# A change to a kernel

A Trainium2 kernel in raw Bass. Each change is traced through the code before it is run; then its result is given, and at the end why.

## The inputs

From the reference program:

~~~python
kernel_name = 'mk_sandwich_d1_jaxref_r8_4c7486'
_drawn_inputs = setup_inputs
def setup_inputs(seed: int=0):
    np.random.seed(seed)
    _w = jnp.asarray
    def _L0_attn_setup():
        import jax, jax.numpy as jnp
        import numpy as np
        Bsz, L, D, N = (2, 256, 128, 16)
        LN_EPS = 1e-05
        key = jax.random.key(seed)
        ks = jax.random.split(key, 5)
        A_log = -jnp.broadcast_to(jnp.log(jnp.arange(1, N + 1, dtype=jnp.float32))[None, :], (D, N))
        return {'x': jax.random.normal(ks[0], (Bsz, L, D), jnp.float32), 'W_dt': jax.random.normal(ks[1], (D, D), jnp.float32) * 0.02, 'b_dt': jnp.zeros((D,), jnp.float32), 'W_B': jax.random.normal(ks[2], (N, D), jnp.float32) * 0.02, 'W_C': jax.random.normal(ks[3], (N, D), jnp.float32) * 0.02, 'D_param': jnp.ones((D,), jnp.float32), 'A_log': A_log, 'gamma': jnp.ones((D,), jnp.float32), 'beta': jnp.zeros((D,), jnp.float32)}
    _L0_attn_in = _L0_attn_setup()
    def _L0_ffn_setup():
        import jax, jax.numpy as jnp
        import numpy as np
        B, S, D, H, E = (2, 256, 128, 512, 8)
        TOP_K = 2
        key = jax.random.key(seed)
        ks = jax.random.split(key, 5)
        scale = 0.02
        return {'x': jax.random.normal(ks[0], (B, S, D), dtype=jnp.float32), 'gate_w': jax.random.normal(ks[1], (D, E), dtype=jnp.float32) * scale, 'gate_b': jnp.zeros((E,), dtype=jnp.float32), 'w1': jax.random.normal(ks[2], (E, D, H), dtype=jnp.float32) * scale, 'b1': jnp.zeros((E, H), dtype=jnp.float32), 'w2': jax.random.normal(ks[3], (E, H, D), dtype=jnp.float32) * scale, 'b2': jnp.zeros((E, D), dtype=jnp.float32)}
    _L0_ffn_in = _L0_ffn_setup()
    _d = {'L0_attn_x': _L0_attn_in['x'], 'L0_attn_W_dt': _L0_attn_in['W_dt'], 'L0_attn_b_dt': _L0_attn_in['b_dt'], 'L0_attn_W_B': _L0_attn_in['W_B'], 'L0_attn_W_C': _L0_attn_in['W_C'], 'L0_attn_D_param': _L0_attn_in['D_param'], 'L0_attn_A_log': _L0_attn_in['A_log'], 'L0_attn_gamma': _L0_attn_in['gamma'], 'L0_attn_beta': _L0_attn_in['beta'], 'L0_ffn_gate_w': _L0_ffn_in['gate_w'], 'L0_ffn_gate_b': _L0_ffn_in['gate_b'], 'L0_ffn_w1': _L0_ffn_in['w1'], 'L0_ffn_b1': _L0_ffn_in['b1'], 'L0_ffn_w2': _L0_ffn_in['w2'], 'L0_ffn_b2': _L0_ffn_in['b2']}
    _x0 = _d['L0_attn_x']
    _d['L0_attn_x'] = jax.random.normal(jax.random.fold_in(jax.random.key(seed), 1), (8, 512, 128), dtype=_x0.dtype)
    del _x0
    return _d
def setup_inputs(seed=0):
    import zlib
    import numpy as np
    out = dict(_drawn_inputs(seed))
    spreads = {'L0_attn_b_dt': (0.0, 0.1),
     'L0_attn_D_param': (1.0, 0.2),
     'L0_attn_gamma': (1.0, 0.2),
     'L0_attn_beta': (0.0, 0.1),
     'L0_ffn_gate_b': (0.0, 0.1),
     'L0_ffn_b1': (0.0, 0.1),
     'L0_ffn_b2': (0.0, 0.1)}
    factors = {}
    for name, (base, spread) in spreads.items():
        noise = np.random.default_rng([zlib.crc32(name.encode()), seed]).standard_normal(out[name].shape)
        drawn = base * np.exp(spread * noise) if base else spread * noise
        out[name] = jnp.asarray(drawn.astype(out[name].dtype))
    for name, factor in factors.items():
        out[name] = (out[name] * factor).astype(out[name].dtype)
    return out
~~~

## The kernel

This version passes the check below. Parts that the changes do not touch are left out, as marked.

~~~python
from contextlib import ExitStack
import concourse.bass as bass
from concourse import mybir
F32 = mybir.dt.float32
F32R = mybir.dt.float32r
BF16 = mybir.dt.bfloat16
I32 = mybir.dt.int32
U32 = mybir.dt.uint32
ALU = mybir.AluOpType
ACT = mybir.ActivationFunctionType
AX = mybir.AxisListType
P = 128
EPS = 1e-5
SEQS, T, D, N = 8, 512, 128, 16
E, HID, TOPK = 8, 512, 2
# ... lines 16 to 27 left out
ALL_TILES = TILE0[-1]
# ... lines 29 to 34 left out
SUMMED = 2
# ... lines 36 to 47 left out
NHT = 3
OUTS = 2
NO = 3
NW = 5
PARTS = 2
PART = E // PARTS
TOP_LINKS, SECOND_LINKS, START_LINKS, SLOT_LINKS = 8, 6, 9, 4
def cut(size):
    return [(g, TILE0[g] + j, min(size, n - j)) for g, n in enumerate(TILES) for j in range(0, n, size)]
LOADS = cut(BATCH)
STORES = cut(OUTS)
LOAD_OF = {q + j: m for m, (_, q, n) in enumerate(LOADS) for j in range(n)}
FIRST_SENT = min(m for m, (g, _, _) in enumerate(LOADS) if g == SENT)
SENT_STORES = [m for m, (g, _, _) in enumerate(STORES) if g == SENT]
STORE_OF = {q + j: m for m, (_, q, n) in enumerate(STORES) for j in range(n)}
END = SEQS * PAIRS
COST = {
    "stats": 1.3, "shift_all": 0.3, "gx": 0.72, "drive": 0.62, "scan": 1.16, "y_stats": 1.3, "x1": 2.45, "y_shift": 0.2,
    "gate_max": 0.5, "softmax": 2.0, "second": 2.05, "starts": 2.4, "slots": 1.8, "mix": 3.4,
    "mix_shift": 0.4,
    "scales_all": 0.9, "norm": 1.6, "norm_u": 1.6, "skip_copy": 0.6, "channels": 0.7, "rows": 0.62, "spread": 0.4, "softplus": 2.7,
    "decay": 0.65, "y_scale": 0.6, "x1_scale": 1.4, "x2": 1.6, "gate_copy": 0.6, "gate_exp": 0.35,
    "mix_scale": 0.6, "result": 1.6, "tile_copy": 0.6, "tile_relu": 0.62, "tile_keep": 0.4,
    "turn": 0.46, "turn_u": 0.46, "states": 0.9, "delta": 0.9, "reduce": 0.9, "gate_turn": 0.46, "gate_logits": 0.9,
    "count": 0.5, "tile_turn": 0.46, "tile_pick": 0.05, "tile_up": 0.94, "tile_down": 0.94,
# ... lines 73 to 79 stand in the diff
MOVES = {"weights_2": 7.2, "clear": 4.0, "rows_out": 0.15, "spread": 2.65, "b_spread": 1.4, "w1_in": 3.6, "w1_out": 3.6, "b2_in": 0.3, "tile_weights": 0.85, "tile_load": 1.0,
         "store": 0.5, "scatter": 0.3, "gather": 0.3, "tile_store": 0.5, "tile_send": 0.3, "yg_load": 1.0}
HOP = 0.18
URGENCY = {
    "weights_2": 19.5, "clear": 5, "stats": 25, "scales_all": 4, "shift_all": 13, "norm": 25.5, "norm_first": 11.5,
    "turn": 21.5, "channels": 12, "states": 10, "rows": 12, "rows_out": 0, "delta": 5.5, "delta_first": 21.5,
    "softplus": 3, "gx": 7.5, "norm_u": 16.5, "turn_u": 25, "skip_copy": 22.5, "spread": 14.5, "b_spread": 9.5,
    "drive": 23.5, "decay": 5.5, "scan": 20.5, "weigh": 16, "reduce": 26.5, "y_stats": 13, "y_scale": 18, "x1": 5.5,
    "x1_scale": 25, "y_shift": 6.5, "x2": 13.5, "gate_turn": 22, "gate_copy": 1, "gate_logits": 3.5, "gate_max": 14,
    "gate_exp": 13.5, "softmax": 8, "second": 20.5, "count": 9, "starts": 14.5, "slots": 6.5, "scatter": 15.5,
    "id_shift": 14.5, "id_set": 28, "tile_ids": 7, "tile_load": 27, "tile_turn": 26.5, "tile_copy": 28,
    "w1_in": 0, "w1_mul": 17, "w1_copy": 17, "w1_out": 18, "b2_in": 19, "tile_weights": 12.5, "tile_pick": 7, "tile_up": 45.5, "tile_relu": 36, "tile_down": 12, "tile_keep": 4, "tile_sum": 4,
    "tile_send": 0, "tile_store": 12.5, "yg_load": 29.5, "gather": 22.5,
    "mix": 25, "mix_scale": 20.5, "mix_shift": 7, "result": 26, "add": 0, "store": 2.5, "dt_add": 7.5,
    "dt_first": 5,
}
WARM, WARM_UP, HEAD_WARM, TURN_WARM = 0.26, 16.0, 14, 2
BUSY_UNTIL = {"DVE": 6.1, "ACT": 6.4, "PE": 7.0, "POOL": 2.7, "SP": 8.5}
PAIR_READS = ("gx", "softmax", "second", "starts", "slots", "y_shift")
POOL_READS = ("weigh", "dt_add")
ROW_DMA, ROW_GAP = ("scatter", "gather", "tile_send"), 1.3
ON = {
    "DVE": "norm_first dt_first stats shift_all gx drive scan y_stats x1 gate_max softmax second starts slots y_shift mix mix_shift add tile_sum tile_ids id_shift",
    "ACT": "id_set scales_all norm norm_u skip_copy channels rows softplus decay y_scale x1_scale x2 gate_copy gate_exp "
           "mix_scale result tile_copy tile_relu tile_keep w1_copy",
    "PE": "turn turn_u states delta delta_first reduce gate_turn gate_logits count tile_turn tile_pick tile_up tile_down w1_mul",
    "POOL": "dt_add weigh scatter gather tile_send",
    "SP": "weights_2 clear rows_out b_spread spread w1_in w1_out b2_in tile_weights tile_load tile_store yg_load store",
}
ENGINE = {kind: engine for engine, kinds in ON.items() for kind in kinds.split()}
def cost(key):
# ... lines 111 to 116 stand in the diff
        todo[kind, i, part] = (URGENCY[kind], [a for a in after if a in todo or a[1] >= 0])
    def scan_of(n):
        return ("scan", n, 1)
    def dt_of(b):
        return ("dt_add" if b else "dt_first", b, 0)
    def before(n, h, far):
        return (2 * n + h - far) // 2, (2 * n + h - far) % 2
    at("weights_2", 0, 0, scan_of(2 * PAIRS), *(("clear", i, 0) for i in range(SETS)))
    for i in range(SETS):
        at("clear", i, 0, scan_of(4 + 4 * i))
    for i in range(PARTS):
        at("w1_in", i, 0, scan_of(W1_FROM))
        for e in range(PART * i, PART * (i + 1)):
# ... lines 130 to 136 stand in the diff
    at("shift_all", 0, 0, ("scales_all", 0, 0))
    for b in range(SEQS):
        n0 = PAIRS * b
        due = scan_of(n0 - PAIRS)
        if b:
            at("norm", b, 0, ("shift_all", 0, 0), due)
        else:
            at("norm_first", 0, 0)
        at("turn", b, 0, ("norm" if b else "norm_first", b, 0))
        at("channels", b, 0, ("turn", b, 0), ("gx", b - 2, 0))
        at("states", b, 0, ("channels", b, 0))
        at("rows", b, 0, ("states", b, 0), ("rows_out", b - 2, 0))
        at("rows_out", b, 0, ("rows", b, 0), ("b_spread", n0 - PAIRS - 1, 0), ("spread", b - 2, NC - 1))
        if b:
            at("delta", b, 0, ("rows", b, 0))
        else:
            at("delta_first", 0, 0, ("states", 0, 0))
        at("softplus", b, 0, ("delta" if b else "delta_first", b, 0), *([dt_of(b - 1)] if b else []))
        at(*dt_of(b), ("softplus", b, 0), ("decay", n0 - PAIRS - 1, 1))
        at("gx", b, 0, dt_of(b), ("drive", n0 - 1, 1))
        at("norm_u", b, 0, ("turn_u", b - 1, 0), ("softplus", b, 0))
        at("turn_u", b, 0, ("norm_u", b, 0), ("reduce", n0 - PAIRS - 1, 0))
        at("skip_copy", b, 0, ("turn_u", b, 0), ("reduce", n0 - PAIRS - 1, 0))
        for q in range(NC):
            at("spread", b, q, ("rows_out", b, 0), ("weigh", n0 - PAIRS + 2 * q + 1, 0))
        for n in range(n0, n0 + PAIRS):
# ... lines 163 to 168 left out
            at("reduce", n, 0, ("weigh", n, 0), ("skip_copy", b, 0), ("x1", b - 1, 0))
        at("y_stats", b, 0, ("reduce", n0 + PAIRS - 1, 0))
        at("y_scale", b, 0, ("y_stats", b, 0))
        at("x1", b, 0, ("y_scale", b, 0))
        at("x1_scale", b, 0, ("x1", b, 0))
# ... lines 174 to 179 left out
    at("y_shift", 0, 0, ("x1", SEQS - 1, 0))
    for g in range(len(GROUPS)):
        at("softmax", g, 0, *(("gate_exp", b, 0) for b in range(FIRST[g], LAST[g] + 1)))
        at("second", g, 0, ("softmax", g, 0))
        at("count", g, 0, ("second", g, 0))
        at("starts", g, 0, ("count", g, 0))
        at("slots", g, 0, ("starts", g, 0))
        for b in range(FIRST[g], LAST[g] + 1):
            for r in range(TOPK * K):
                at("scatter", b, r, ("slots", g, 0), ("clear", g % SETS, 0),
                   *([("id_shift" if r >= K else "id_set", b, 0)] if g == SENT else []),
                   *(("tile_load", m, 0) for m, (gg, _, _) in enumerate(LOADS) if gg == g - SETS))
            if g == SENT:
                at("id_set", b, 0, *(("scatter", b - NX2, r) for r in range(TOPK * K)))
                at("id_shift", b, 0, *(("scatter", b, r) for r in range(K)))
        for m, (gg, q, n) in enumerate(LOADS):
            if gg == g:
                if g == SENT:
                    at("tile_ids", m, 0, ("tile_load", m, 0))
                at("tile_load", m, 0, ("tile_turn", m - NB, 0), *([("tile_ids", m - NB, 0)] if LOADS[m - NB][0] == SENT else []),
                   *(("scatter", b, r) for b in range(FIRST[g], LAST[g] + 1) for r in range(TOPK * K)))
                at("tile_turn", m, 0, ("tile_load", m, 0), ("tile_copy", m - 1, 0))
                at("tile_copy", m, 0, ("tile_turn", m, 0),
                   *([("tile_up", LOADS[m - NB][1] + LOADS[m - NB][2] - 1, 0)] if m >= NB else []))
        for q in range(TILE0[g], TILE0[g + 1]):
            at("tile_weights", q, 0, ("slots", g, 0), ("tile_relu", q - NW, 0), ("w1_out", PARTS - 1, 0))
            at("tile_pick", q, 0, ("slots", g, 0), ("tile_turn", LOAD_OF[q], 0), ("tile_up", q - 1, 0))
            at("tile_up", q, 0, ("tile_copy", LOAD_OF[q], 0), ("tile_weights", q, 0), ("tile_up", q - 1, 0),
# ... lines 208 to 214 stand in the diff
                    ("tile_store", m - NO, 0)]
                at(keep_of(m), m, 0, ("tile_down", q, 0), *kept)
                if g == SENT:
                    for j in range(STORES[m][2]):
                        at("tile_send", STORES[m][1] + j, 0, (keep_of(m), m, 0), ("tile_ids", LOAD_OF[STORES[m][1] + j], 0))
                else:
                    at("tile_store", m, 0, (keep_of(m), m, 0))
        for b in range(FIRST[g], LAST[g] + 1):
            if g == SENT:
                at("yg_load", b, 0, ("weigh", END - 1, 0), *(("tile_send", q, 0) for q in range(TILE0[g], TILE0[g + 1])))
            for r in range(TOPK * K if g != SENT else 0):
                at("gather", b, r, *([("weigh", END - 1, 0)] if b >= NYG else []),
                   *(("tile_store", m, 0) for m, (gg, _, _) in enumerate(STORES) if gg == g))
            at("mix", b, 0, ("store", b - NMIX, 0), ("slots", len(GROUPS) - 1, 0),
               *([("yg_load", b, 0)] if g == SENT else (("gather", b, r) for r in range(TOPK * K))))
            at("mix_scale", b, 0, ("mix", b, 0))
            at("mix_shift", b, 0, ("mix_scale", b, 0), ("y_shift", 0, 0))
            at("result", b, 0, ("mix_shift", b, 0))
            at("add", b, 0, ("result", b, 0))
            at("store", b, 0, ("add", b, 0))
    return todo
MISC_USE = {"turn": "channels", "states": "rows", "delta": "softplus", "turn_u": "skip_copy", "gate_turn": "gate_copy",
            "gate_logits": "gate_max", "count": "starts", "tile_turn": "tile_copy", "w1_mul": "w1_copy"}
# ... lines 238 to 241 left out
        last = max(time for time, kind, i, _ in steps if kind == "scan") + COST["scan"]
        alone = 1 + max(i for time, kind, i, _ in steps if kind == "tile_up" and time < last)
    return planned(alone), alone
def paced(steps):
    scans = max(time for time, kind, _, _ in steps if kind == "scan")
    outs = sorted(time + COST[kind] for time, kind, _, _ in steps if kind == "tile_down")
    return {(kind, b, r): sum(out < time for out in outs) for time, kind, b, r in steps if kind in ROW_DMA and time > scans}
def pairs_ended(steps):
    last = None
# ... lines 251 to 257 left out
def planned(alone):
    todo = tasks(alone)
    left = {key: len(set(after)) for key, (_, after) in todo.items()}
    opens = {}
    for key, (_, after) in todo.items():
        for a in set(after):
# ... lines 264 to 281 left out
    scans_left = SEQS * N
# ... lines 283 to 295 left out
    while any(ready.values()):
        best = None
        for engine, keys in ready.items():
# ... lines 299 to 310 left out
        while WARM_UP < free["PE"] < best[0] and scans_left and (y_open or not tiles_begun):
# ... lines 312 to 314 left out
        now, engine = best
# ... lines 316 to 333 left out
        tiles_left -= key[0] == "tile_down"
        tiles_begun += key[0] == "tile_down"
# ... lines 336 to 352 left out
def program(nc, x, w_dt_t, w_bc_t, b_dt, d_param, a_log, gamma, beta, gate_rows, gate_row, w1_rows, w1_row, w2, b2, out):
# ... lines 354 to 360 left out
    with ExitStack() as ctx:
        def sb(name, shape, dt=F32):
            return ctx.enter_context(nc.sbuf_tensor(name, shape, dt))
        def bank(name, n=1):
# ... lines 365 to 367 left out
        before = sb("before", [P, P])
# ... lines 369 to 380 left out
        b2_s = sb("b2_s", [3, E * D], BF16)
        ones_b = sb("ones_b", [3, P], BF16)
        b2_rep = sb("b2_rep", [P, E * D])
        w2_f = sb("w2_f", [P, E * HC * D])
        none = sb("none", [P, P], BF16)
        x1 = sb("x1", [P, SEQS * K, D])
        st = sb("st", [P, SEQS, K, 6])
        mv = sb("mv", [P, SEQS, K, 2])
        lv = sb("lv", [P, 2, SEQS, K])
        rs = sb("rs", [P, 2, SEQS, K])
        nb_x = sb("nb_x", [P, 2, SEQS, K])
# ... lines 392 to 405 left out
        mv_y = sb("mv_y", [P, SEQS, K, 2])
        lv_y = sb("lv_y", [P, K])
        rs_y = sb("rs_y", [P, SEQS, K])
        shift = sb("shift", [P, SEQS * K])
# ... lines 410 to 445 left out
        pos = sb("pos", [P, TOPK, SEQS * K], U32)
        weight = sb("weight", [P, TOPK, SEQS * K])
        past = sb("past", [1, TM, E])
        exp_f = sb("exp_f", [1, TM])
        expert = sb("expert", [1, ALL_TILES], I32)
# ... lines 451 to 453 left out
        hid_t = sb("hid_t", [P, NHT, HID])
        ot = sb("ot", [P, NO, OUTS * D])
# ... lines 456 to 476 left out
        y_ps = bank("y_ps")
        misc = bank("misc")
        out_ps = bank("out_ps")
        hid_ps = [bank(f"hid_ps{i}") for i in range(NHID)]
        names = """pool_set dve_set small small_w small_a w2_in decay_exp decay_set zero_set stats moments logs scales
            x_shift normed normed_u turned_u skip_ready turned xa_ready rows_ps rows_ready z_ps sp_read sp_abs sp_exp sp_log
            dt_ready gx_ready decayed driven scanned weighed reduced y_stats y_mom y_log y_scale
            x1_ready x1_stats x1_mom x1_log x1_scale x1_shift x2_ready x2_turned x2_copied logits_ps logits_ready
            gate_less b2_parts b2_left b2_in minus_set w1_ps w1_set w1_out route_less route_max route_exp top_chain second_chain mask_ready prefix_ready start_chain prefix_used
            slot_chain routed mix_half mix_ready mix_stats mix_mom mix_log
            mix_scale shift_half mix_shift result_ready out_ready tile_turned tile_ready tile_hid hid_t_ready
            tile_out tile_copied clear_set y_shifted id_ready id_shifted dst_ready b2_spread""".split()
        s = {n: ctx.enter_context(nc.semaphore(n)) for n in names}
        x_loaded = [ctx.enter_context(nc.semaphore(f"x_loaded{i}")) for i in range(SEQS)]
# ... lines 491 to 493 left out
        scattered = [ctx.enter_context(nc.semaphore(f"scattered{i}")) for i in range(NX2)]
        gathered = [ctx.enter_context(nc.semaphore(f"gathered{i}")) for i in range(SEQS)]
        w1_loaded = [ctx.enter_context(nc.semaphore(f"w1_loaded{i}")) for i in range(PARTS)]
        w_loaded = [ctx.enter_context(nc.semaphore(f"w_loaded{i}")) for i in range(NW)]
        tile_loaded = [ctx.enter_context(nc.semaphore(f"tile_loaded{i}")) for i in range(NB)]
        sent = [ctx.enter_context(nc.semaphore(f"sent{i}")) for i in range(NO)]
        stored = [ctx.enter_context(nc.semaphore(f"stored{i}")) for i in range(NO)]
        written = [ctx.enter_context(nc.semaphore(f"written{i}")) for i in range(NMIX)]
        zeroed = [ctx.enter_context(nc.semaphore(f"zeroed{i}")) for i in range(SETS)]
        steps, alone = order()
        pace = paced(steps)
        pairs = pairs_ended(steps)
        def after(eng, sem, n):
            if n > 0:
                eng.wait_ge(sem, n)
        def chain(eng, sem, per, index):
            n = [0]
            def link(ins):
                n[0] += 1
                ins.then_inc(sem, 1)
                eng.wait_ge(sem, per * index + n[0])
            return link
        def hidden(q):
            if q < alone:
# ... lines 518 to 523 stand in the diff
                    parts[kind](i, part)
        def yg(b):
            if b < NYG:
                return yg_first[:, b]
            i = b - NYG
            return c_rep[:].rearrange("p q n t -> p (q n t)")[:, i * TOPK * T:(i + 1) * TOPK * T].rearrange("p (r d) -> p r d", d=D)
        def blank():
            return w2_f[:, 0:TM * (D + 1)]
        def w1_part(i):
            held = (w_tile[:, 0:PART].rearrange("p e h -> p (e h)"), yg_first[:].rearrange("p b r d -> p (b r d)"))[i]
            return held.rearrange("p (e h) -> p e h", e=PART)
        def x2_sent(eng, b):
            after(eng, scattered[b % NX2], 16 * TOPK * K * (b // NX2 + 1))
        def tiles_sent(o, last):
            return sum(STORES[m][2] for m in SENT_STORES if m % NO == o and m <= last)
        def out_free(eng, m):
            if m in SENT_STORES:
                eng.wait_ge(sent[m % NO], 16 * tiles_sent(m % NO, m))
            else:
                eng.wait_ge(stored[m % NO], 16 * (m // NO + 1))
        def loads_done(eng, g):
            last = max(m for m, (gg, _, _) in enumerate(LOADS) if gg == g)
            for i in range(NB):
                eng.wait_ge(tile_loaded[i], 16 * ((last - i) // NB + 1))
        def group_stored(eng, g):
            last = max(m for m, (gg, _, _) in enumerate(STORES) if gg == g)
            for o in range(NO):
                after(eng, stored[o], 16 * ((last - o) // NO + 1))
        block = ctx.enter_context(nc.Block())
        @block.sync
        def _(sp):
            def weights_2(_, __):
# ... lines 556 to 569 left out
            def b_spread(n, _):
# ... lines 571 to 573 left out
                after(sp, s["driven"], 2 * (n - NBR + 1))
# ... lines 575 to 577 left out
            def spread(b, q):
                if q == 0:
                    sp.wait_ge(rows_stored[b % 2], 16 * (b // 2 + 1))
                after(sp, s["weighed"], PAIRS * (b - 1) + 2 * (q + 1))
# ... lines 582 to 589 left out
            def b2_in(_, __):
                sp.wait_ge(s["b2_parts"], 3)
                for i in range(3):
                    sp.dma_start(b2_s[i:i + 1, :].rearrange("p (e d) -> p e d", e=E), b2_part[:, i, :]).then_inc(s["b2_in"], 16)
            def tile_weights(q, _):
# ... lines 595 to 599 left out
                e = sp.value_load(expert[0:1, q:q + 1], min_val=0, max_val=E - 1)
                after(sp, s["hid_t_ready"], q - NW + 1)
                sp.dma_start(w_tile[:, q % NW], w1_dram[bass.ds(e, 1)].rearrange("e p c -> (e p) c")).then_inc(
                    w_loaded[q % NW], 16)
            def tile_load(m, _):
# ... lines 605 to 608 left out
                after(sp, s["tile_turned"], m - NB + 1)
# ... lines 610 to 614 left out
            def tile_store(m, _):
                g, q, n = STORES[m]
                sp.wait_ge(s["tile_copied"], m + 1)
                j = q - TILE0[g]
                sp.dma_start(slots_out[g][j * P:(j + n) * P, :].rearrange("(j p) d -> p j d", p=P),
                             ot[:, m % NO, 0:n * D].rearrange("p (j d) -> p j d", d=D)).then_inc(stored[m % NO], 16)
            def yg_load(b, _):
                for o in range(NO):
                    sp.wait_ge(sent[o], 16 * tiles_sent(o, len(STORES)))
# ... lines 624 to 628 left out
            def store(b, _):
                sp.wait_ge(s["out_ready"], b + 1)
                sp.dma_start(x_out[b], mix[:, b % NMIX]).then_inc(written[b % NMIX], 16)
            sp.dma_start(x1[:, 0:K], x_in[0]).then_inc(x_loaded[0], 16)
            for dst, src in ((w_bc[:], w_bc_t), (w_dt[:], w_dt_t)):
                sp.dma_start(dst, src).then_inc(s["small_w"], 16)
            for b in range(1, SEQS):
                sp.dma_start(x1[:, K * b:K * (b + 1)], x_in[b]).then_inc(x_loaded[b], 16)
            sp.dma_start(b2_rep[:], b2.rearrange("e d -> (e d)")[None, :].to_broadcast([P, E * D])).then_inc(s["b2_spread"], 16)
# ... lines 638 to 640 left out
            walk(dict(weights_2=weights_2, clear=clear, rows_out=rows_out, b_spread=b_spread, spread=spread,
                      w1_in=w1_in, w1_out=w1_out, b2_in=b2_in, tile_weights=tile_weights,
                      tile_load=tile_load, tile_store=tile_store, yg_load=yg_load, store=store))
            for i in range(NMIX):
                sp.wait_ge(written[i], 16 * (SEQS // NMIX))
        @block.gpsimd
        def _(pool):
# ... lines 648 to 661 left out
            def dt_add(b, _):
                pairs_done("dt_add", b)
                pool.wait_ge(s["sp_log"], b + 1)
                after(pool, s["decayed"], N * (b - 1))
                after(pool, s["gx_ready"], b - 1)
                nc.gpsimd.tensor_tensor(dt[:, b % 2], sp_l[:], sp_r[:], ALU.add).then_inc(s["dt_ready"], 1)
            def weigh(n, _):
# ... lines 669 to 673 left out
                after(pool, s["reduced"], n - NCH + 1)
# ... lines 675 to 679 left out
                    pool.wait_ge(s["tile_out"], pace[kind, b, r])
            def scatter(b, r):
# ... lines 682 to 690 left out
                nc.gpsimd.indirect_dma_start(
                    out=slots_in[g % SETS], out_offset=bass.IndirectOffsetOnAxis(pos[:, r // K, K * b + r % K:K * b + r % K + 1], 0),
                    in_=x2[:, b % NX2, r % K, 0:D + 1], in_offset=None).then_inc(scattered[b % NX2], 16)
            def gather(b, r):
# ... lines 695 to 700 left out
                nc.gpsimd.indirect_dma_start(
                    out=yg(b)[:, r, :], out_offset=None, in_=slots_out[g],
                    in_offset=bass.IndirectOffsetOnAxis(pos[:, r // K, K * b + r % K:K * b + r % K + 1], 0)
                ).then_inc(gathered[b], 16)
            def tile_send(q, _):
                m = STORE_OF[q]
                pool.wait_ge(s["tile_copied"], m + 1)
                pool.wait_ge(s["dst_ready"], LOAD_OF[q] - FIRST_SENT + 1)
                j, i = q - STORES[m][1], q - TILE0[SENT]
                nc.gpsimd.indirect_dma_start(
                    out=yg_dram, out_offset=bass.IndirectOffsetOnAxis(dst[:, i:i + 1], 0),
                    in_=ot[:, m % NO, j * D:(j + 1) * D], in_offset=None).then_inc(sent[m % NO], 16)
# ... lines 713 to 741 left out
        def _(act):
# ... lines 743 to 755 left out
            def norm(b, _):
                act.wait_ge(s["x_shift"], 2)
                after(act, s["turned"], b - 1)
                for k in range(K):
                    last = nc.scalar.activation(xn[:, b % 2, k], x1[:, K * b + k], ACT.Identity, bias=nb_x[:, 1, b, k:k + 1],
                                                scale=rs[:, 1, b, k:k + 1])
                last.then_inc(s["normed"], 1)
            def norm_u(b, _):
                after(act, s["turned_u"], b)
                for k in range(K):
                    last = nc.scalar.activation(xu[:, k], x1[:, K * b + k], ACT.Identity, bias=nb_x[:, 0, b, k:k + 1],
                                                scale=rs[:, 0, b, k:k + 1])
                last.then_inc(s["normed_u"], 1)
            def skip_copy(b, _):
                act.wait_ge(s["turned_u"], b + 1)
                after(act, s["reduced"], PAIRS * (b - 2) + 1)
                nc.scalar.activation(u_t[:, b % 2], misc[:], ACT.Identity, scale=skip[:, 0:1]).then_inc(s["skip_ready"], 1)
            def channels(b, _):
                act.wait_ge(s["turned"], b + 1)
                after(act, s["gx_ready"], b - 1)
                nc.scalar.activation(xa[:, b % 2], misc[:], ACT.Identity, bias=bet[:, 0:1],
                                     scale=gam[:, 0:1]).then_inc(s["xa_ready"], 1)
            def rows_copy(b, _):
                act.wait_ge(s["rows_ps"], b + 1)
                after(act, rows_stored[b % 2], 16 * (b // 2))
                nc.scalar.activation(rows[:, b % 2], misc[0:2 * N, :], ACT.Copy).then_inc(s["rows_ready"], 1)
            def softplus(b, _):
                act.wait_ge(s["z_ps"], b + 1)
                after(act, s["dt_ready"], b)
# ... lines 785 to 791 left out
            def decay_(n, h):
# ... lines 793 to 798 left out
                after(act, s["scanned"], i - NA + 1)
# ... lines 800 to 804 left out
            def x1_scale(b, _):
                act.wait_ge(s["x1_mom"], b + 1)
                nc.scalar.activation(lv_1[:], mv_1[:, :, 1], ACT.Ln, bias=eps[:, 0:1])
                nc.scalar.activation(nm_1[:], mv_1[:, :, 0], ACT.Copy, scale=-1.0).then_inc(s["x1_log"], 1)
# ... lines 809 to 814 left out
            def x2_norm(b, _):
# ... lines 816 to 818 left out
                for k in range(K):
                    last = nc.scalar.activation(x2[:, b % NX2, k, 0:D - 1], x1[:, K * b + k, 0:D - 1], ACT.Identity, bias=nb_1[:, k:k + 1],
                                                scale=rs_1[:, k:k + 1])
                last.then_inc(s["x2_ready"], 1)
            def id_set(b, _):
# ... lines 824 to 826 left out
                nc.scalar.activation(x2[:, b % NX2, :, D], id_i[:, K * (b - FIRST[SENT]):K * (b - FIRST[SENT] + 1)],
                                     ACT.Copy).then_inc(s["id_ready"], 1)
            def gate_copy(b, _):
                act.wait_ge(s["x2_turned"], b + 1)
                after(act, s["logits_ps"], b)
                nc.scalar.activation(x2_t[:], misc[:], ACT.Copy).then_inc(s["x2_copied"], 1)
            def gate_exp(b, _):
                act.wait_ge(s["route_less"], b + 1)
                at = K * (b - FIRST[GROUP_OF[b]])
                nc.scalar.activation(r_exp[:, at:at + K], logit[:], ACT.Exp).then_inc(s["route_exp"], 1)
            def w1_copy(e, _):
                act.wait_ge(s["w1_ps"], e + 1)
                nc.scalar.activation(w1_part(e // PART)[:, e % PART], misc[:], ACT.Copy).then_inc(s["w1_set"], 1)
            def tile_copy(m, _):
                g, q, n = LOADS[m]
                act.wait_ge(s["tile_turned"], m + 1)
                if m >= NB:
                    act.wait_ge(s["tile_hid"], LOADS[m - NB][1] + LOADS[m - NB][2])
                nc.scalar.activation(xt_t[:, m % NB, 0:n * P], misc[:, 0:n * P], ACT.Copy).then_inc(s["tile_ready"], 1)
            def tile_relu(q, _):
                act.wait_ge(s["tile_hid"], q + 1)
                after(act, s["tile_out"], q - NHT + 1)
                nc.scalar.activation(hid_t[:, q % NHT], hidden(q)[:], ACT.Relu).then_inc(s["hid_t_ready"], 1)
            def tile_keep(m, _):
                g, q, n = STORES[m]
# ... lines 852 to 858 stand in the diff
            def result(b, _):
                act.wait_ge(s["mix_shift"], b + 1)
                for k in range(K):
                    last = nc.scalar.activation(mix[:, b % NMIX, k], mix[:, b % NMIX, k], ACT.Identity, bias=nb_f[:, b % NMIX, k:k + 1],
                                                scale=rs_m[:, b % NMIX, k:k + 1])
                last.then_inc(s["result_ready"], 1)
            act.preload_act_table_set("natural_log_exp_and_others")
            for dst, src in ((gam[:], gamma[:, None]), (bet[:], beta[:, None]), (decay[:], a_log), (bdt[:], b_dt[:, None]),
                             (skip[:], d_param[:, None])):
                act.dma_start(dst, src).then_inc(s["small_a"], 16)
            act.wait_ge(s["dve_set"], 1)
            scales(0, 1, 1)
            act.wait_ge(s["small_a"], 16 * 5)
            nc.scalar.activation(decay[:], decay[:], ACT.Exp).then_inc(s["decay_exp"], 1)
            walk(dict(scales_all=lambda _, __: scales(1, SEQS, 2), norm=norm, norm_u=norm_u, skip_copy=skip_copy, channels=channels, rows=rows_copy,
                      softplus=softplus, decay=decay_, y_scale=y_scale, x1_scale=x1_scale, x2=x2_norm,
                      gate_copy=gate_copy, id_set=id_set, gate_exp=gate_exp, tile_copy=tile_copy,
                      tile_relu=tile_relu, tile_keep=tile_keep, w1_copy=w1_copy, mix_scale=mix_scale, result=result))
        @block.vector
        def _(dve):
            def moments(src, st_, mv_, st_sem, mv_sem, n):
                for k in range(K):
                    last = nc.vector.bn_stats(out=st_[:, k, :], in_=src(k))
                last.then_inc(st_sem, 1)
# ... lines 883 to 886 left out
            def stats(b, _):
                dve.wait_ge(x_loaded[b], 16)
                moments(lambda k: x1[:, K * b + k, :], st[:, b], mv[:, b], s["stats"], s["moments"], b + 1)
# ... lines 890 to 895 left out
            def gx(b, _):
                if b == 0:
                    dve.wait_ge(s["sp_log"], 1)
                    nc.vector.tensor_tensor(dt[:, 0], sp_l[:], sp_r[:], ALU.add).then_inc(s["dt_ready"], 1)
                dve.wait_ge(s["dt_ready"], b + 1)
                after(dve, s["driven"], N * b)
                nc.vector.tensor_tensor(gx_ps[:], dt[:, b % 2], xa[:, b % 2], ALU.mult).then_inc(s["gx_ready"], 1)
            def drive(n, h):
# ... lines 904 to 909 left out
                after(dve, s["scanned"], i - NU + 1)
                nc.vector.tensor_tensor(u_ps[i % NU][:], b_rep[:, n % NBR, h], gx_ps[:], ALU.mult).then_inc(s["driven"], 1)
            def scan(n, h):
# ... lines 913 to 915 left out
                if h == 0:
                    after(dve, s["weighed"], n - NH + 1)
                nc.vector.tensor_tensor_scan(hs[:, n % NH, h * T:(h + 1) * T], ab[:, i % NA], u_ps[i % NU][:], 0.0, ALU.mult,
                                             ALU.add).then_inc(s["scanned"], 1)
            def y_stats(b, _):
                dve.wait_ge(s["reduced"], PAIRS * (b + 1))
                moments(lambda k: y_ps[:, k * P:(k + 1) * P], st_y, mv_y[:, b], s["y_stats"], s["y_mom"], b + 1)
            def x1_sum(b, _):
                dve.wait_ge(s["y_scale"], b + 1)
                for k in range(K):
                    last = nc.vector.scalar_tensor_tensor(out=x1[:, K * b + k], in0=y_ps[:, k * P:(k + 1) * P], scalar=rs_y[:, b, k:k + 1],
                                                          in1=x1[:, K * b + k], op0=ALU.mult, op1=ALU.add)
                last.then_inc(s["x1_ready"], 1)
                dve.wait_ge(s["x1_ready"], b + 1)
                moments(lambda k: x1[:, K * b + k, :], st_1, mv_1, s["x1_stats"], s["x1_mom"], b + 1)
            def gate_max(b, _):
                dve.wait_ge(s["logits_ps"], b + 1)
                after(dve, s["route_exp"], b)
# ... lines 934 to 939 left out
            def top(link, c, p, kk):
                link(nc.vector.tensor_reduce(best[:, c, 0:kk], p[:, 0:kk], AX.X, ALU.max))
                link(nc.vector.tensor_tensor(eq[:, 0:kk], p[:, 0:kk], over_experts(best[:, c], kk), ALU.is_equal))
                link(nc.vector.scalar_tensor_tensor(out=cand[:, 0:kk], in0=eq[:, 0:kk], scalar=-float(E), in1=iota_e[:, 0:kk],
                                                    op0=ALU.mult, op1=ALU.add))
                link(nc.vector.tensor_reduce(pick[:, 0:kk], cand[:, 0:kk], AX.X, ALU.min))
            def softmax(g, _):
# ... lines 947 to 949 left out
                link(nc.vector.tensor_reduce(r_sum[:, 0:kk], r_exp[:, 0:kk], AX.X, ALU.add))
# ... lines 951 to 954 left out
            def second(g, _):
                kk = K * GROUPS[g]
                link = chain(dve, s["second_chain"], SECOND_LINKS, g)
                link(nc.vector.scalar_tensor_tensor(out=prob_2[:, 0:kk], in0=hot[:, 0, 0:kk], scalar=-2.0, in1=prob[:, 0:kk],
                                                    op0=ALU.mult, op1=ALU.add))
                top(link, 1, prob_2, kk)
                link(nc.vector.tensor_tensor(hot[:, 1, 0:kk], cand[:, 0:kk], over_experts(pick, kk), ALU.is_equal))
                nc.vector.tensor_tensor(mask[:, 0:kk], hot[:, 0, 0:kk], hot[:, 1, 0:kk], ALU.add).then_inc(s["mask_ready"], 1)
            def starts(g, _):
# ... lines 964 to 969 left out
                link(nc.vector.tensor_tensor_scan(run[:, 0:E * kk], restart[GROUPS[g]][:].rearrange("p e k -> p (e k)"),
                                                  tot[:, 0:E * kk], 0.0, ALU.mult, ALU.add))
                link(nc.vector.tensor_scalar(cnt_i[:], by_expert(run)[:, :, kk - 1], float(P - 1), None, ALU.add))
                link(nc.vector.tensor_scalar(til_i[:], cnt_i[:], 7, None, ALU.logical_shift_right))
                link(nc.vector.tensor_copy(til[:], til_i[:]))
                link(nc.vector.tensor_tensor_scan(end[:], ones[:, 0:E], til[:], 0.0, ALU.mult, ALU.add))
                link(nc.vector.tensor_tensor(beg[:], end[:], til[:], ALU.subtract))
                link(nc.vector.scalar_tensor_tensor(out=by_expert(pos_a), in0=beg[:, :, None].to_broadcast([P, E, kk]),
                                                    scalar=float(P), in1=by_expert(run), op0=ALU.mult, op1=ALU.add))
                link(nc.vector.tensor_tensor(pos_b[:, 0:E * kk], pos_a[:, 0:E * kk], tot[:, 0:E * kk], ALU.subtract))
                nc.vector.tensor_tensor(pos_e[:, 0:kk], misc[:, 0:kk * E].rearrange("p (k e) -> p k e", k=kk),
                                        pos_b[:, 0:E * kk].rearrange("p (e k) -> p k e", e=E),
                                        ALU.add).then_inc(s["prefix_used"], 1)
            def slots(g, _):
# ... lines 984 to 991 left out
                link(nc.vector.tensor_reduce(pos_f[:, :, 0:kk], pos_h[:, :, 0:kk], AX.X, ALU.add))
# ... lines 993 to 995 left out
                link(nc.vector.tensor_reduce(exp_f[:, 0:nt], past[:, 0:nt], AX.X, ALU.add))
                nc.vector.tensor_scalar(expert[:, TILE0[g]:TILE0[g + 1]], exp_f[:, 0:nt], float(E - 1), None,
                                        ALU.min).then_inc(s["routed"], 1)
            def mix_sum(b, _):
                dve.wait_ge(gathered[b], 16 * (TOPK if GROUP_OF[b] == SENT else TOPK * K))
                after(dve, written[b % NMIX], 16 * (b // NMIX))
# ... lines 1002 to 1005 left out
                for k in range(K):
                    last = nc.vector.scalar_tensor_tensor(out=mix[:, b % NMIX, k], in0=yg(b)[:, K + k],
                                                          scalar=weight[:, 1, K * b + k:K * b + k + 1],
                                                          in1=mix[:, b % NMIX, k], op0=ALU.mult, op1=ALU.add)
                last.then_inc(s["mix_ready"], 1)
                dve.wait_ge(s["mix_ready"], b + 1)
                moments(lambda k: mix[:, b % NMIX, k, :], st_m, mv_m[:, b % NMIX], s["mix_stats"], s["mix_mom"], b + 1)
            def y_shift(_, __):
                nc.vector.scalar_tensor_tensor(out=shift[:].rearrange("p (b k) -> p b k", b=SEQS), in0=mv_y[:, :, :, 0], scalar=-1.0,
                                               in1=rs_y[:], op0=ALU.mult, op1=ALU.mult).then_inc(s["y_shifted"], 1)
            def mix_shift(b, _):
                if b == 0:
                    dve.wait_ge(s["y_shifted"], 1)
                dve.wait_ge(s["mix_scale"], b + 1)
                nc.vector.scalar_tensor_tensor(out=nb_m[:, b % NMIX], in0=mv_m[:, b % NMIX, :, 0], scalar=-1.0, in1=rs_m[:, b % NMIX],
                                               op0=ALU.mult, op1=ALU.mult).then_inc(s["shift_half"], 1)
                dve.wait_ge(s["shift_half"], b + 1)
                nc.vector.tensor_tensor(nb_f[:, b % NMIX], nb_m[:, b % NMIX], shift[:, K * b:K * (b + 1)], ALU.add).then_inc(s["mix_shift"], 1)
            def add(b, _):
                dve.wait_ge(s["result_ready"], b + 1)
                nc.vector.tensor_tensor(mix[:, b % NMIX], mix[:, b % NMIX], x1[:, K * b:K * (b + 1), :],
                                        ALU.add).then_inc(s["out_ready"], 1)
            def ids(b):
                return x2[:, b % NX2, :, D]
            def id_shift(b, _):
                dve.wait_ge(scattered[b % NX2], 16 * (TOPK * K * (b // NX2) + K))
                nc.vector.tensor_scalar(ids(b), ids(b), float(SENT_ROWS), None, ALU.add).then_inc(s["id_shifted"], 1)
            def tile_sum(m, _):
                g, q, n = STORES[m]
# ... lines 1035 to 1047 stand in the diff
                dve.wait_ge(tile_loaded[m % NB], 16 * (m // NB + 1))
                i = q - TILE0[g]
                nc.vector.tensor_tensor(dst[:, i:i + n], xt[:, m % NB, 0:n, D], spare[:, i:i + n], ALU.min).then_inc(s["dst_ready"], 1)
            nc.vector.memset(eps[:, 0:1], EPS)
            nc.vector.memset(eps[:, 1:2], EPS * EPS)
            nc.vector.memset(none[:], 0.0).then_inc(s["zero_set"], 1)
            nc.vector.memset(x2[:, :, :, D], NOWHERE)
            nc.vector.memset(x2[:, :, :, D - 1], 1.0)
            nc.vector.memset(ones_b[:], 1.0)
            nc.vector.memset(ones[:], 1.0).then_inc(s["dve_set"], 1)
            stats(0, 0)
            shift_x(0, 1, 1)
            dve.wait_ge(s["x_shift"], 1)
            for k in range(K):
                last = nc.vector.tensor_scalar(xn[:, 0, k], x1[:, k], rs[:, 1, 0, k:k + 1], nb_x[:, 1, 0, k:k + 1], ALU.mult, ALU.add)
            last.then_inc(s["normed"], 1)
            for r in restart.values():
                nc.vector.memset(r[:], 1.0)
            dve.wait_ge(s["decay_exp"], 1)
            nc.vector.tensor_scalar(decay[:], decay[:], -1.0, None, ALU.mult).then_inc(s["decay_set"], 1)
            dve.wait_ge(s["decay_set"], 1)
            for r in restart.values():
                nc.vector.memset(r[:, :, 0], 0.0)
            dve.wait_ge(s["pool_set"], 2)
# ... lines 1072 to 1074 left out
            walk(dict(stats=stats, shift_all=lambda _, __: shift_x(1, SEQS, 2),
                      gx=gx, drive=drive, scan=scan, y_stats=y_stats, x1=x1_sum, gate_max=gate_max, y_shift=y_shift,
                      softmax=softmax, second=second, starts=starts, slots=slots, mix=mix_sum,
                      mix_shift=mix_shift, add=add, tile_sum=tile_sum, tile_ids=tile_ids, id_shift=id_shift))
        @block.tensor
        def _(pe):
# ... lines 1081 to 1113 left out
            def reduce(n, _):
                b, r = n // PAIRS, n % PAIRS
                if r == 0:
                    after(pe, s["x1_ready"], b)
                    nc.tensor.matmul(y_ps[:], none[0:1], none[0:1, 0:1].to_broadcast([1, T]), start=True, stop=False)
                    pe.wait_ge(s["skip_ready"], b + 1)
                    for k in range(K):
                        nc.tensor.matmul(y_ps[:, k * P:(k + 1) * P], u_t[:, b % 2, k * P:(k + 1) * P], ident[:], start=False,
                                         stop=False, is_transpose=True)
                pe.wait_ge(s["weighed"], n + 1)
                for h in range(2):
                    for k in range(K):
                        last = nc.tensor.matmul(y_ps[:, k * P:(k + 1) * P], ch[:, n % NCH, h * T + k * P:h * T + (k + 1) * P],
# ... lines 1127 to 1169 left out
            def warm(_, y_open):
                nc.tensor.matmul(y_ps[:] if y_open else out_ps[:], none[:], none[:, 0:1].to_broadcast([P, T]),
                                 start=not y_open, stop=not y_open)
            picked = {}
            def tile_pick(q, _):
                g = max(g for g in range(len(GROUPS)) if TILE0[g] <= q)
                if q == TILE0[g]:
                    pe.wait_ge(s["routed"], g + 1)
                    pe.wait_ge(s["w2_in"], 16)
                    pe.wait_ge(s["b2_in"], 16 * 3)
                picked[q] = pe.value_load(expert[0:1, q:q + 1], min_val=0, max_val=E - 1)
            def tile_up(q, _):
                m = LOAD_OF[q]
                j = q - LOADS[m][1]
                if j == 0:
                    pe.wait_ge(s["tile_ready"], m + 1)
                pe.wait_ge(w_loaded[q % NW], 16 * (q // NW + 1))
                if q >= alone:
                    pe.wait_ge(s["scanned"], 2 * END)
                after(pe, s["hid_t_ready"], q - (NLATE + NHID if q >= alone else NHID) + 1)
                for c in range(HC):
                    last = nc.tensor.matmul(hidden(q)[:, c * P:(c + 1) * P], w_tile[:, q % NW, c * P:(c + 1) * P],
                                            xt_t[:, m % NB, j * P:(j + 1) * P], start=True, stop=True)
                last.then_inc(s["tile_hid"], 1)
            def tile_down(q, _):
# ... lines 1195 to 1208 stand in the diff
            for i in range(HEAD_WARM):
                warm(i, 0)
            pe.wait_ge(s["pool_set"], 2)
            turn_x(0, 0)
            for i in range(TURN_WARM):
                warm(i, 0)
            pe.wait_ge(s["small_w"], 16 * 2)
            walk(dict(turn=lambda b, r: turn_x(b, r) if b else None, delta_first=delta, turn_u=turn_u, states=states, delta=delta, reduce=reduce,
                      gate_turn=gate_turn, gate_logits=gate_logits, count=count,
                      warm=warm, w1_mul=w1_mul, tile_turn=tile_turn, tile_pick=tile_pick, tile_up=tile_up, tile_down=tile_down))
def kernel(**inputs):
    import numpy as np
    import concourse.bacc as bacc
    from concourse.bass_utils import run_bass_kernel_spmd
    a = {k: np.asarray(v) for k, v in inputs.items()}
    arrays = {
        "x": a["L0_attn_x"],
        "w_dt_t": a["L0_attn_W_dt"].T,
        "w_bc_t": np.concatenate([a["L0_attn_W_B"], a["L0_attn_W_C"]]).T,
        "b_dt": a["L0_attn_b_dt"],
        "d_param": a["L0_attn_D_param"],
        "a_log": a["L0_attn_A_log"],
        "gamma": a["L0_attn_gamma"],
        "beta": a["L0_attn_beta"],
# ... lines 1233 to 1242 left out
    out = nc.dram_tensor("out", (SEQS, T, D), F32, kind="ExternalOutput").ap()
# ... lines 1244 to 1246 left out
~~~

## The check

Each version is built for the chip and then run in the instruction-level simulator with its race detector on. The run must end, and the outputs must be finite and agree with the reference within bounds. A version can fail by a data race, a semaphore race, a deadlock, NaN or inf, wrong values, a read of memory that it has not written, or a refusal by the build. The simulator fills memory that was never written with NaN and refuses most reads of bytes that still belong to an earlier tile. The race detector takes semaphore waits and drains, with what follows from them, as order. Queue order serves between TensorE's matmuls and transposes, except in the row-tile case below; on another engine it does not order a compute instruction's write after an earlier compute instruction's read, whatever the distance. It also counts as data races, when nothing orders them, two engines on one PSUM bank and 32-partition quadrant, reads included; two matmuls from different row tiles of one tiling mode into one bank and quadrant; and two Pool instructions in which different Q7 cores both read or both write the same 16 partitions, the cores being counted from each operand's start partition. A wait on an engine's compute instruction covers its earlier compute instructions. Most reads of SBUF or PSUM bytes last written under another tensor's name are refused, padding included.

## Change 1, to the kernel above

~~~diff
--- before.py
+++ after.py
@@ -73,7 +73,7 @@
     "dt_add": 1.3, "norm_first": 0.9, "delta_first": 0.5, "dt_first": 0.65, "weigh": 2.4, "scatter": 1.27, "gather": 1.27, "add": 0.7,
     "weights_2": 0.4, "clear": 0.4, "rows_out": 0.4, "b_spread": 0.4, "w1_in": 0.4, "w1_mul": 1.9, "w1_copy": 0.65, "w1_out": 0.4, "b2_in": 1.2, "tile_weights": 0.7, "tile_load": 0.4, "tile_store": 0.4,
     "tile_send": 1.27, "yg_load": 0.8, "tile_ids": 0.2, "id_shift": 0.2, "id_set": 0.3,
-    "store": 0.4, "tile_sum": 0.6,
+    "store": 0.4, "tile_sum": 1.1,
 }
 BIAS_COST = 0.25
 LANDING = 2.4
@@ -111,6 +111,9 @@
     return COST[key[0]] + (BIAS_COST if key[0] == "tile_down" and key[1] < TILE0[SUMMED] else 0.0)
 def keep_of(m):
     return "tile_sum" if STORES[m][0] >= SUMMED else "tile_keep"
+def two_banks(m):
+    return STORES[m][0] >= SUMMED
+FIRST_LATE = min(m for m in range(len(STORES)) if two_banks(m))
 def tasks(alone):
     todo = {}
     def at(kind, i, part, *after):
@@ -130,7 +133,7 @@
             at("w1_mul", e, 0, ("w1_in", i, 0), ("w1_copy", e - 1, 0))
             at("w1_copy", e, 0, ("w1_mul", e, 0))
         at("w1_out", i, 0, ("w1_copy", PART * (i + 1) - 1, 0))
-    at("b2_in", 0, 0)
+    at("b2_in", 0, 0, scan_of(4))
     for b in range(1, SEQS):
         at("stats", b, 0)
     at("scales_all", 0, 0, *(("stats", b, 0) for b in range(1, SEQS)))
@@ -208,7 +211,7 @@
                *((("tile_relu", q - NLATE - NHID, 0), scan_of(END - 1)) if q >= alone else (("tile_relu", q - NHID, 0),)))
             at("tile_relu", q, 0, ("tile_up", q, 0), ("tile_down", q - NHT, 0))
             m = STORE_OF[q]
-            at("tile_down", q, 0, ("tile_relu", q, 0), ("tile_pick", q, 0), ("b2_in", 0, 0), (keep_of(m - 1), m - 1, 0), ("weights_2", 0, 0),
+            at("tile_down", q, 0, ("tile_relu", q, 0), ("tile_pick", q, 0), ("b2_in", 0, 0), *([(keep_of(m - 2), m - 2, 0), ("x1", SEQS - 1, 0)] if two_banks(m) else [(keep_of(m - 1), m - 1, 0)]), ("weights_2", 0, 0),
                ("tile_down", q - 1, 0))
             if q == STORES[m][1] + STORES[m][2] - 1:
                 kept = [("tile_send", STORES[m - NO][1] + j, 0) for j in range(STORES[m - NO][2])] if m - NO in SENT_STORES else [
@@ -518,6 +521,8 @@
                 return hid_ps[q % NHID]
             free = u_ps + [gx_ps] + [hid_ps[(alone + i) % NHID] for i in range(NHID)]
             return free[(q - alone) % len(free)]
+        def out_bank(m):
+            return y_ps if two_banks(m) and m % 2 == FIRST_LATE % 2 else out_ps
         def walk(parts):
             for _, kind, i, part in steps:
                 if kind in parts:
@@ -852,7 +857,7 @@
                 act.wait_ge(s["tile_out"], q + n)
                 if m >= NO:
                     out_free(act, m - NO)
-                nc.scalar.activation(ot[:, m % NO, 0:n * D], out_ps[:, 0:n * D], ACT.Copy).then_inc(s["tile_copied"], 1)
+                nc.scalar.activation(ot[:, m % NO, 0:n * D], out_bank(m)[:, 0:n * D], ACT.Copy).then_inc(s["tile_copied"], 1)
             def mix_scale(b, _):
                 act.wait_ge(s["mix_mom"], b + 1)
                 rsqrt(mv_m[:, b % NMIX, :, 1], lv_m[:, b % NMIX], rs_m[:, b % NMIX], s["mix_log"], s["mix_scale"], b + 1)
@@ -1035,13 +1040,13 @@
                 if q == TILE0[g]:
                     dve.wait_ge(s["routed"], g + 1)
                     dve.wait_ge(s["b2_spread"], 16)
+                e_of = [dve.value_load(expert[0:1, q + j:q + j + 1], min_val=0, max_val=E - 1) for j in range(n)]
                 dve.wait_ge(s["tile_out"], q + n)
                 if m >= NO:
                     out_free(dve, m - NO)
                 for j in range(n):
-                    e = dve.value_load(expert[0:1, q + j:q + j + 1], min_val=0, max_val=E - 1)
-                    last = nc.vector.tensor_tensor(ot[:, m % NO, j * D:(j + 1) * D], out_ps[:, j * D:(j + 1) * D],
-                                                   b2_rep[:, bass.ds(e * D, D)], ALU.add)
+                    last = nc.vector.tensor_tensor(ot[:, m % NO, j * D:(j + 1) * D], out_bank(m)[:, j * D:(j + 1) * D],
+                                                   b2_rep[:, bass.ds(e_of[j] * D, D)], ALU.add)
                 last.then_inc(s["tile_copied"], 1)
             def tile_ids(m, _):
                 g, q, n = LOADS[m]
@@ -1195,14 +1200,16 @@
                 m = STORE_OF[q]
                 j = q - STORES[m][1]
                 if j == 0:
-                    after(pe, s["tile_copied"], m)
+                    after(pe, s["tile_copied"], m - 1 if two_banks(m) else m)
+                    if two_banks(m):
+                        pe.wait_ge(s["x1_ready"], SEQS)
                 e = picked.pop(q)
                 biased = STORES[m][0] < SUMMED
                 if biased:
-                    nc.tensor.matmul(out_ps[:, j * D:(j + 1) * D], ones_b[:], b2_s[:, bass.ds(e * D, D)], start=True, stop=False)
+                    nc.tensor.matmul(out_bank(m)[:, j * D:(j + 1) * D], ones_b[:], b2_s[:, bass.ds(e * D, D)], start=True, stop=False)
                 pe.wait_ge(s["hid_t_ready"], q + 1)
                 for c in range(HC):
-                    last = nc.tensor.matmul(out_ps[:, j * D:(j + 1) * D], hid_t[:, q % NHT, c * P:(c + 1) * P],
+                    last = nc.tensor.matmul(out_bank(m)[:, j * D:(j + 1) * D], hid_t[:, q % NHT, c * P:(c + 1) * P],
                                             w2_f[:, bass.ds(e * HC * D + c * D, D)], start=(c == 0 and not biased), stop=(c == HC - 1))
                 last.then_inc(s["tile_out"], 1)
             pe.wait_ge(s["zero_set"], 1)
~~~

### Trace

**Step 1. Hunks, in order.**
- `COST["tile_sum"]` goes from 0.6 to 1.1. It feeds the planner only, so it can reorder queues.
- `two_banks(m)` is true for stores of groups at or above `SUMMED` = 2. `FIRST_LATE` is the first such store, called f below.
- `b2_in` now has the planner dependency `scan_of(4)`. It touches `b2_s` and semaphore `b2_in`.
- `tile_down` planner edges for late stores: keep of m-2 plus `("x1", 7, 0)`, instead of keep of m-1.
- `out_bank(m)` gives `y_ps` for f, f+2, ... and `out_ps` otherwise.
- `tile_keep` and `tile_sum` read `out_bank(m)`. In `tile_sum` the `expert` loads move ahead of the `tile_out` wait.
- `tile_down` writes `out_bank(m)`, waits `tile_copied` at m-1 for late stores, and waits `x1_ready` at 8.

**Step 2. `b2_in`.** Could a PE wait now precede the load? PE waits `s["b2_in"]` at 48 in `tile_pick` at the first tile of each group. That pick depends on `slots`, which needs whole sequences with `PAIRS` pairs each. `scan_of(4)` is pair 4, inside the early scans. The three DMAs still give 48, and `b2_parts` is still awaited. The SP queue merely issues them later, after something that does not need them. No cycle appears.

**Step 3. Moved `expert` loads.** Who writes `expert[0:1, q+j]`? `slots` does, on DVE, with `routed` incremented. At `q == TILE0[g]` the wait `dve.wait_ge(s["routed"], g + 1)` stands before the new line, and later stores of the group follow it on the same queue. With n = 2, two values are live at once; with n = 1, one. `e_of[j] * D` covers columns up to 7*128+127 = 1023 of `b2_rep`, which has 1024. This closes.

**Step 4. `y_ps` taken over from the reductions.** Its users are PE (`reduce`, `warm`) and DVE (`y_stats`, `x1_sum`). The last read is `x1_sum(7)`, which increments `x1_ready` on its final k; PE waits `s["x1_ready"]` at `SEQS` = 8. That instruction follows the stats reads on DVE, so they are covered. PE's own earlier writes finish in program order. `warm` is planned only while `scans_left`, and x1(7) follows all scans, so no warm matmul lands in `y_ps` later. The `out_ps` form needs `not tiles_begun`. This bank handover is sound.

**Step 5. Accumulation bits.** Late stores have `biased` false, so c = 0 carries `start=True`. For j = 1 that start clears the bank's bits, while j = 0 is already complete and its data stays. Columns 0:256 of fp32 fit in one bank. DVE reading one PSUM operand and one SBUF operand is legal.

**Step 6. Middle late stores.** Take m = f+3, in `out_ps`. The wait is `tile_copied` ≥ f+2, meaning copies 0..f+1 if counts arrive in order. Copy f+1 was the previous reader of `out_ps`. Copies f, f+1, f+2 are all DVE, hence one ordered incrementer. For m = f+2 in `y_ps`, the wait is f+1, which covers copy f. The last store works alike. `ot` has three slots, guarded by `out_free(dve, m - NO)`.

**Step 7. The boundary at f.** `tile_copied` has two incrementers: ACT's `tile_keep` for stores up to f-1, DVE's `tile_sum` from f on. Previously PE's first matmul of store f waited `tile_copied` ≥ f, which needed ACT's copy f-1; DVE's increment came after `tile_out`, so after ACT's. What orders them now?
- PE at store f waits `tile_copied` ≥ f-1, which covers copies up to f-2 only.
- DVE's `tile_sum(f)` waits `tile_out` ≥ q+n and `out_free` for store f-3. Neither names copy f-1.
- Therefore the direct order between ACT's increment f-1 and DVE's increment f has gone.

**Step 8. Is there an indirect order?** PE waits `hid_t_ready` ≥ q+1, an ACT increment. If ACT's queue has `tile_keep(f-1)` before the last `tile_relu` of store f, that wait covers it. Let q0 be the first tile of f. `tile_relu(q0+1)` needs `tile_down(q0-2)` since `NHT` = 3, while `tile_keep(f-1)` needs `tile_down(q0-1)`. The relu is therefore eligible one tile earlier. `tile_up` can run ahead of `tile_down`, and the late tiles have extra hidden banks. With PE saturated, both relus of f precede the keep on ACT, and no order remains.

A gap in the tile stream at the group change would put the keep first; so would group f-1 ending before `y_scale(7)`, since `x1_ready` then covers ACT. `TILES`, `GROUPS` and part of the planner are left out, so the exact queue is not printed. The pacing of scatters by `tile_out` counts after the last scan does suggest that tiles run beside the scatters of a later group.

**Step 9. Consequence where unordered.** `tile_store(f-1)` on SP waits `tile_copied` ≥ f, and `tile_down` of f+1 waits ≥ f. Either ACT's f-1 or DVE's f can supply that count. That is a wait which different increments can meet. It would also let PE overwrite `out_ps` while ACT reads it, and let SP send an unwritten `ot` slot; both stem from the same count.

**Step 10. Planner order of sums.** Could `tile_sum(m+1)` be placed before `tile_sum(m)` now that `tile_down` no longer forces it? Sum m is ready first, because `tile_down` is chained. A tie while DVE does `mix` is decided by lines left out; this remains unsettled and lesser. A hang is not suggested, since the planner's edges match the emitted waits.

**Step 11. Weighing.** The reused bank, bits, expert loads and b2 timing close. The open place is the shared `tile_copied` count at the ACT to DVE change. No printed wait orders its increments f-1 and f, and only a favourable ACT queue position would. The forecast is a semaphore race there, with substantial doubt because the group boundary may have a gap that orders the two copies.

Verdict before the run: it fails with a semaphore race (chance of passing: 42 in 100).

### Result

The version passed the check.

## Why change 1 passed

A near version failed with a data race:

~~~text
PsumBankConflict: PSUM bank conflict (core 0): Activation READ(out_ps) and the earlier PE WRITE(out_ps) both use PSUM bank 5, partitions 0-31, and nothing orders them: the earlier instruction is PE instruction #1661 and engine Activation is only synchronized with PE instructions through #1653.
Prior Instruction I-10393 :  PE Matmult out=[dt.float32@out_ps_set:[[512, 128], [1, 128]]] in=[dt.float32@w2_f_set:R[PE_tmp_10391][[4096, 128], [1, 128]], dt.float32@hid_t_set+896:[[1536, 128], [1, 128]]] start_tensor_calc=False stop_tensor_calc=True tile_size=(128, 128) tile_position=(0, 0)  update:S[tile_out]++1
[cut]
~~~

From that version to this one:

~~~diff
--- before.py
+++ after.py
@@ -114,4 +114,5 @@
 def two_banks(m):
     return STORES[m][0] >= SUMMED
+FIRST_LATE = min(m for m in range(len(STORES)) if two_banks(m))
 def tasks(alone):
     todo = {}
@@ -522,5 +523,5 @@
             return free[(q - alone) % len(free)]
         def out_bank(m):
-            return y_ps if two_banks(m) and m % 2 else out_ps
+            return y_ps if two_banks(m) and m % 2 == FIRST_LATE % 2 else out_ps
         def walk(parts):
             for _, kind, i, part in steps:
~~~

The easiest place to break is the first late store, f = `FIRST_LATE`. For late stores PE waits only `tile_copied` ≥ m - 1, so at f nothing in that wait covers `tile_keep` of f-1, which still reads `out_ps`. What keeps this right is `m % 2 == FIRST_LATE % 2` in `out_bank`: store f goes to `y_ps`, already released by `pe.wait_ge(s["x1_ready"], SEQS)`. Store f+1 is the first late one in `out_ps`, and its wait for count f covers copy f-1.

The near version had `m % 2`. The two expressions differ only if f is even, so there f shared `out_ps` with f-1. The message fits: an Activation read of `out_ps` against PE #1661, with Activation synchronized only through #1653. The write starts at column 0 and, at `hid_t_set+896`, is slot 1, chunk c = 3: the last matmul of a j = 0 tile. The pair is `tile_keep(f-1)` and the first `tile_down` of f: in the printed code only `tile_keep` reads `out_ps` on ACT, and every other such pair is ordered by a `tile_copied` or `tile_out` wait. The check's rule on two engines in one bank and quadrant decides it; the PSUM page states the same hazard for the chip.

The `tile_copied` increments by ACT and DVE drew no report either, so waits order them on this schedule, likely through a later ACT increment.

The trace in hindsight. Step 8 went wrong: "With PE saturated, both relus of f precede the keep on ACT, and no order remains." Only one eligibility was compared; no queue was derived. The message, with the planner unchanged between the versions, indicates that the first relu of f likely precedes `tile_keep(f-1)`, since otherwise `pe.wait_ge(s["hid_t_ready"], q + 1)` would have ordered the pair. It says nothing of the second relu. If the keep stands before that one, `tile_down` waits for it and `dve.wait_ge(s["tile_out"], q + n)` passes the order to DVE. That is the likely path; the printed code allowed it without proving it, so the forecast deserved less weight.

Step 9 carried the same unproved premise into its overwrite and unwritten-slot claims. Step 6 tried f+2 and f+3 but not f and f+1, where the handover from a single bank happens. Step 7 rightly saw that the wait covers copies only up to f-2, yet never stated that `FIRST_LATE` parity makes this harmless for the bank.

To carry over. When one result bank becomes two and the wait is loosened by one store, check the first store under the new rule: it must take the bank that the last old store did not use, unless a wait still covers that store's copy. Where two engines increment one semaphore, follow indirect waits before calling their increments unordered.
